# A change to a kernel

A Trainium2 kernel in Tile for eight cores. Each change is traced through the code before it is run; then its result is given, and at the end why.

## The inputs

From the reference program:

~~~python
kernel_name = 'mk_macaron_d2_jaxref_r8_c91a48'
~~~

The reference program's inputs, by name, type and shape, before any split over the cores:

~~~text
L0_attn_x: bfloat16 [2, 1024, 256]
L0_attn_w_qkv: bfloat16 [6144, 256]
L0_attn_w_out: bfloat16 [256, 2048]
L0_ffn_w_gate_up: bfloat16 [2048, 256]
L0_ffn_w_proj: bfloat16 [256, 1024]
L1_attn_W_Q: bfloat16 [256, 256]
L1_attn_W_K: bfloat16 [256, 256]
L1_attn_W_V: bfloat16 [256, 256]
L1_ffn_gate_w: bfloat16 [8, 256]
L1_ffn_gate_b: bfloat16 [8]
L1_ffn_W1: bfloat16 [8, 128, 256]
L1_ffn_W2: bfloat16 [8, 256, 128]
L1_ffn_W3: bfloat16 [8, 128, 256]
L1_ffn_Ws1: bfloat16 [128, 256]
L1_ffn_Ws2: bfloat16 [256, 128]
L1_ffn_Ws3: bfloat16 [128, 256]
~~~

## The kernel

This version passes the check below.

~~~python
import numpy as np
import ml_dtypes
from concourse import mybir, bass
BF = mybir.dt.bfloat16
HF = mybir.dt.float16
F32 = mybir.dt.float32
ACT = mybir.ActivationFunctionType
ALU = mybir.AluOpType
AX = mybir.AxisListType
GROUPS = [list(range(8))]
EPS_LN = 1e-5
EPS_RMS = float(np.finfo(np.float32).eps)
RZ_LO = 1e-30
RZ_HI = 1e25
SCALE = 1.0 / float(np.sqrt(128.0))
def input_shard_spec():
    eight = ("core_a", "core_b", "hbm")
    return {
        "L0_attn_x": ("core_a", ("core_b", "hbm"), None),
        "L0_ffn_w_gate_up": (eight, None),
        "L0_ffn_w_proj": (None, eight),
        "L0_attn_w_out": (None, eight),
        "L1_ffn_W1": (eight, None, None),
        "L1_ffn_W2": (eight, None, None),
        "L1_ffn_W3": (eight, None, None),
    }
def _bf(a):
    return np.ascontiguousarray(np.asarray(a, np.float32)).astype(ml_dtypes.bfloat16)
def _hf(a):
    return np.ascontiguousarray(np.asarray(a, np.float32)).astype(np.float16)
def _rope_tables():
    inv = 1.0 / 10000.0 ** (np.arange(0, 128, 2, dtype=np.float64) / 128)
    f = inv[:, None] * np.arange(1024, dtype=np.float64)[None, :]
    cos = np.concatenate([np.cos(f), np.cos(f)], 0)
    sin = np.concatenate([-np.sin(f), np.sin(f)], 0)
    return _hf(np.stack([cos, sin], 1))
def _xpos_tables():
    j = np.arange(128, dtype=np.float64)
    sv = (2 * j + 0.4 * 256) / (1.4 * 256)
    inv = 1.0 / 10000.0 ** (j / 128)
    n = np.arange(1024, dtype=np.float64)
    ang = inv[:, None] * n[None, :]
    lg = np.log(sv)[:, None] * (n / 64.0)[None, :] + np.log(0.96875) * n[None, :]
    qs, ks = np.exp(lg), np.exp(-lg)
    t = np.stack([np.cos(ang) * qs, np.sin(ang) * qs, np.cos(ang) * ks, np.sin(ang) * ks], 1)
    t = t.reshape(128, 4, 4, 256)
    return _bf(np.stack([t[:, :, r % 4, :] for r in range(8)], 0))
def _small_tables():
    w = np.zeros((8, 128, 4), np.float32)
    for r in range(8):
        for j in range(4):
            w[r, :, j] = 1.0 if j < r % 4 else 0.0
    return w
def kernel(tc, ins, outs):
    nc = tc.nc
    x_in = ins["L0_attn_x"]
    out = outs[0]
    rope_d = nc.inline_tensor(_rope_tables(), name="rope_tab")
    xpos_d = nc.inline_tensor(_xpos_tables(), name="xpos_tab")
    small_d = nc.inline_tensor(_small_tables(), name="small_tab")
    ident_d = nc.inline_tensor(_bf(np.eye(128)), name="ident_tab")
    identh_d = nc.inline_tensor(_hf(np.eye(128)), name="identh_tab")
    causal_d = nc.inline_tensor(_bf(np.triu(np.ones((128, 128)))), name="causal_tab")
    from contextlib import ExitStack
    with ExitStack() as es:
        P = es.enter_context(tc.sbuf_pool(name="persist", bufs=1))
        W = es.enter_context(tc.sbuf_pool(name="work", bufs=2))
        PS = es.enter_context(tc.psum_pool(name="ps", bufs=2))
        def pt(shape, dt, name):
            return P.tile(shape, dt, name=name)
        def ps_s():
            return PS.tile([128, 2, 512], F32, name="ps_s", tag="s", bufs=2)
        def ps_o():
            return PS.tile([128, 512], F32, name="ps_o", tag="o", bufs=2)
        def ps_m():
            return PS.tile([128, 512], F32, name="ps_m", tag="m", bufs=2)
        def ps_t(dt=BF):
            return PS.tile([128, 1024], dt, name="ps_t", tag="m", bufs=2)
        pid_sp = nc.sync.partition_id()
        pid_pe = nc.tensor.partition_id()
        x = pt([128, 2, 256], F32, "x")
        xb = pt([128, 2, 256], BF, "xb")
        nc.sync.dma_start(out=xb[:], in_=x_in[0].rearrange("(t p) d -> p t d", p=128))
        wgu = pt([128, 2, 256], BF, "wgu")
        nc.scalar.dma_start(out=wgu[:], in_=ins["L0_ffn_w_gate_up"][:, :].rearrange("(t p) d -> p t d", p=128))
        wpr = pt([128, 2, 128], BF, "wpr")
        nc.scalar.dma_start(out=wpr[:], in_=ins["L0_ffn_w_proj"][:, :].rearrange("(t p) h -> p t h", p=128))
        identh = pt([128, 128], HF, "identh")
        nc.sync.dma_start(out=identh[:], in_=identh_d[:, :])
        ident = pt([128, 128], BF, "ident")
        nc.sync.dma_start(out=ident[:], in_=ident_d[:, :])
        wqkv = pt([128, 3, 2, 256], BF, "wqkv")
        wq_r = ins["L0_attn_w_qkv"][:, :].rearrange("(s r t p) d -> s r p t d", s=3, r=8, p=128)
        for s_ in range(3):
            nc.sync.dma_start(out=wqkv[:, s_], in_=wq_r[s_, bass.ds(pid_sp, 1)].squeeze(0))
        wo = pt([128, 2, 256], BF, "wo")
        nc.scalar.dma_start(out=wo[:], in_=ins["L0_attn_w_out"][:, :].rearrange("(t p) h -> p t h", p=128))
        w13 = pt([128, 2, 256], BF, "w13")
        nc.scalar.dma_start(out=w13[:, 0, :], in_=ins["L1_ffn_W1"][0])
        nc.scalar.dma_start(out=w13[:, 1, :], in_=ins["L1_ffn_W3"][0])
        w2 = pt([128, 2, 128], BF, "w2")
        nc.scalar.dma_start(out=w2[:], in_=ins["L1_ffn_W2"][0].rearrange("(t p) i -> p t i", p=128))
        rope = pt([128, 2, 1024], HF, "rope")
        nc.sync.dma_start(out=rope[:], in_=rope_d[:, :, :])
        ws13 = pt([128, 2, 256], BF, "ws13")
        nc.sync.dma_start(out=ws13[:, 0, :], in_=ins["L1_ffn_Ws1"][:, :])
        nc.sync.dma_start(out=ws13[:, 1, :], in_=ins["L1_ffn_Ws3"][:, :])
        ws2 = pt([128, 2, 128], BF, "ws2")
        nc.sync.dma_start(out=ws2[:], in_=ins["L1_ffn_Ws2"][:, :].rearrange("(t p) i -> p t i", p=128))
        gw = pt([8, 256], BF, "gw")
        nc.sync.dma_start(out=gw[:], in_=ins["L1_ffn_gate_w"][:, :])
        gbb = pt([128, 8], BF, "gbb")
        nc.sync.dma_start(out=gbb[:], in_=ins["L1_ffn_gate_b"][:].unsqueeze(0).to_broadcast([128, 8]))
        wr = pt([128, 3, 2, 256], BF, "wr")
        for i, n in enumerate(("L1_attn_W_Q", "L1_attn_W_K", "L1_attn_W_V")):
            nc.sync.dma_start(out=wr[:, i], in_=ins[n][:, :].rearrange("(t p) o -> p t o", p=128))
        xpos = pt([128, 4, 256], BF, "xpos")
        nc.sync.dma_start(out=xpos[:], in_=xpos_d[bass.ds(pid_sp, 1)].squeeze(0))
        wm = pt([128, 4], F32, "wm")
        nc.sync.dma_start(out=wm[:], in_=small_d[bass.ds(pid_sp, 1)].squeeze(0))
        causal = pt([128, 128], BF, "causal")
        nc.sync.dma_start(out=causal[:], in_=causal_d[:, :])
        onesb = pt([128, 1], BF, "onesb")
        nc.vector.memset(onesb[:], 1.0)
        onesf = pt([128, 1], F32, "onesf")
        nc.vector.memset(onesf[:], 1.0)
        mhalf = pt([128, 2], F32, "mhalf")
        nc.gpsimd.memset(mhalf[:], -0.5)
        def quant(w, groups, n):
            wg = w.rearrange("p (g k) -> p g k", k=64)
            s = pt([128, groups], F32, f"qs{n}")
            nc.vector.tensor_reduce(out=s[:], in_=wg, axis=AX.X, op=ALU.add, apply_absolute_value=True)
            sb = pt([128, groups], BF, f"qsb{n}")
            nc.vector.tensor_scalar(out=sb[:], in0=s[:], scalar1=1.0 / 64, scalar2=1e-8, op0=ALU.mult, op1=ALU.max)
            th = pt([128, 2, groups], F32, f"qth{n}")
            k = 0.5 + 2.0 ** -9
            nc.vector.tensor_scalar(out=th[:, 0], in0=sb[:], scalar1=k, scalar2=None, op0=ALU.mult)
            nc.vector.tensor_scalar(out=th[:, 1], in0=sb[:], scalar1=-k, scalar2=None, op0=ALU.mult)
            a = pt([128, groups, 64], BF, f"qa{n}")
            b = pt([128, groups, 64], BF, f"qb{n}")
            shp = [128, groups, 64]
            nc.vector.tensor_tensor(out=a[:], in0=wg, in1=th[:, 0].unsqueeze(2).to_broadcast(shp), op=ALU.is_gt)
            nc.vector.tensor_tensor(out=b[:], in0=wg, in1=th[:, 1].unsqueeze(2).to_broadcast(shp), op=ALU.is_lt)
            nc.vector.tensor_tensor(out=a[:], in0=a[:], in1=b[:], op=ALU.subtract)
            nc.vector.tensor_tensor(out=b[:], in0=a[:], in1=sb[:].unsqueeze(2).to_broadcast(shp), op=ALU.mult)
            nc.vector.tensor_tensor(out=b[:], in0=b[:], in1=wg, op=ALU.subtract)
            nc.vector.tensor_tensor(out=b[:], in0=b[:], in1=wg, op=ALU.add)
            return b
        def transposes(blocks, dst, engine="v"):
            p = ps_t()
            for i, blk in enumerate(blocks):
                nc.tensor.transpose(p[:, i * 128:(i + 1) * 128], blk, ident[:])
            src = p[:, : 128 * len(blocks)]
            if engine == "v":
                nc.vector.tensor_copy(dst, src)
            else:
                nc.scalar.copy(dst, src)
        def exchange(dst, src, **kw):
            with tc.collective(replica_groups=GROUPS, shared_outs=[dst], sems=1) as cc:
                inc = cc.remote_dma_broadcast_einops(dst, src, remote_sem=cc.sems[0], **kw)
                cc.wait_inc(cc.sems[0], inc, acquire=[dst])
        AG = dict(repeat="R p f -> S p R f")
        A2A = dict(rearrange="R p (S f) -> S p R f")
        q_gu = quant(wgu[:].rearrange("p t d -> p (t d)"), 8, "gu")
        gu_m = pt([128, 512], BF, "gu_m")
        qg = q_gu[:].rearrange("p g k -> p (g k)")
        transposes([qg[:, t * 256 + dk * 128: t * 256 + dk * 128 + 128] for dk in range(2) for t in range(2)], gu_m[:], "s")
        guT = pt([128, 8, 512], BF, "guT")
        exchange(guT[:], gu_m[:], **AG)
        q_pr = quant(wpr[:].rearrange("p t h -> p (t h)"), 4, "pr")
        pr_m = pt([128, 256], BF, "pr_m")
        qp = q_pr[:].rearrange("p g k -> p (g k)")
        transposes([qp[:, t * 128:(t + 1) * 128] for t in range(2)], pr_m[:], "s")
        prT = pt([128, 8, 256], BF, "prT")
        exchange(prT[:], pr_m[:], **AG)
        def layernorm_T(dst, n):
            for t in range(2):
                st = W.tile([128, 6], F32, name="ln_st")
                nc.vector.bn_stats(out=st[:], in_=x[:, t, :])
                mv = W.tile([128, 2], F32, name="ln_mv")
                nc.vector.bn_aggr(out=mv[:], in_=st[:])
                ve = W.tile([128, 1], F32, name="ln_ve")
                nc.vector.tensor_scalar(out=ve[:], in0=mv[:, 1:2], scalar1=EPS_LN, scalar2=None, op0=ALU.add)
                rs = W.tile([128, 1], F32, name="ln_rs")
                nc.gpsimd.tensor_tensor(out=rs[:], in0=ve[:], in1=mhalf[:, 0:1], op=ALU.pow)
                xn = W.tile([128, 256], HF, name="ln_xn")
                nc.vector.tensor_scalar(out=xn[:], in0=x[:, t, :], scalar1=mv[:, 0:1], scalar2=rs[:], op0=ALU.subtract, op1=ALU.mult)
                p = ps_t(HF)
                for dk in range(2):
                    nc.tensor.transpose(p[:, dk * 128:(dk + 1) * 128], xn[:, dk * 128:(dk + 1) * 128], identh[:])
                nc.vector.tensor_copy(dst[:, :, t * 128:(t + 1) * 128], p[:, :256].rearrange("p (k n) -> p k n", k=2))
        def ffn(n, between=None):
            xnT = W.tile([128, 2, 256], HF, name="xnT")
            layernorm_T(xnT, n)
            res = between() if between else None
            hT = W.tile([128, 8, 256], BF, name="hT", bufs=1)
            hsq = W.tile([128, 8, 256], BF, name="hsq", bufs=1)
            for j2 in range(4):
                ps = ps_s()
                for gu in range(2):
                    for jj in range(2):
                        j = 2 * j2 + jj
                        for dk in range(2):
                            slot = gu * 4 + j // 2
                            lw = guT[:, slot, dk * 256 + (j % 2) * 128: dk * 256 + (j % 2) * 128 + 128]
                            nc.tensor.matmul(ps[:, gu, jj * 256:(jj + 1) * 256], lw, xnT[:, dk, :], start=dk == 0, stop=dk == 1)
                sg = W.tile([128, 512], BF, name="sg")
                nc.scalar.activation(sg[:], ps[:, 0, :], ACT.Silu)
                hv = hT[:, 2 * j2: 2 * j2 + 2, :].rearrange("p a b -> p (a b)")
                nc.vector.tensor_tensor(out=hv, in0=ps[:, 1, :], in1=sg[:], op=ALU.mult)
                nc.scalar.activation(hsq[:, 2 * j2: 2 * j2 + 2, :].rearrange("p a b -> p (a b)"), hv, ACT.Square)
            ss = ps_m()
            y = ps_o()
            for t in range(2):
                for j in range(8):
                    nc.tensor.matmul(y[:, t * 256:(t + 1) * 256], hT[:, j, t * 128:(t + 1) * 128], prT[:, j, :], start=j == 0, stop=j == 7)
            for t in range(2):
                for j in range(8):
                    nc.tensor.matmul(ss[:, t:t + 1], hsq[:, j, t * 128:(t + 1) * 128], onesb[:], start=j == 0, stop=j == 7)
            ms = W.tile([128, 2], F32, name="ms")
            nc.vector.tensor_scalar(out=ms[:], in0=ss[:, 0:2], scalar1=4.0 / 1024, scalar2=4.0 * EPS_RMS, op0=ALU.mult, op1=ALU.add)
            ir = W.tile([128, 2], F32, name="ir")
            nc.gpsimd.tensor_tensor(out=ir[:], in0=ms[:], in1=mhalf[:], op=ALU.pow)
            for t in range(2):
                nc.vector.scalar_tensor_tensor(out=x[:, t, :], in0=y[:, t * 256:(t + 1) * 256], scalar=ir[:, t:t + 1], in1=x[:, t, :], op0=ALU.mult, op1=ALU.add)
            return res
        def prep_rest():
            ex_m = pt([128, 768], BF, "ex_m")
            transposes([w13[:, a, dk * 128:(dk + 1) * 128] for a in range(2) for dk in range(2)] + [w2[:, t, :] for t in range(2)], ex_m[:], "s")
            wo_m = pt([128, 512], BF, "wo_m")
            transposes([wo[:, t, h * 128:(h + 1) * 128] for h in range(2) for t in range(2)], wo_m[:], "s")
            sh = pt([128, 768], BF, "sh")
            transposes([ws13[:, a, dk * 128:(dk + 1) * 128] for a in range(2) for dk in range(2)] + [ws2[:, t, :] for t in range(2)], sh[:], "s")
            qkvT = pt([128, 2, 768], BF, "qkvT")
            for dk in range(2):
                transposes([wqkv[:, s, h, dk * 128:(dk + 1) * 128] for s in range(3) for h in range(2)], qkvT[:, dk, :], "v")
            gwT = pt([128, 2, 8], BF, "gwT")
            p = ps_t()
            for dk in range(2):
                nc.tensor.transpose(p[:, dk * 8:(dk + 1) * 8], gw[:, dk * 128:(dk + 1) * 128], ident[:8, :8])
            nc.vector.tensor_copy(gwT[:].rearrange("p a b -> p (a b)"), p[:, :16])
            return ex_m, wo_m, sh, qkvT, gwT
        nc.vector.tensor_copy(x[:], xb[:])
        ex_m, wo_m, sh, qkvT, gwT = prep_rest()
        exT = pt([128, 8, 768], BF, "exT")
        exchange(exT[:], ex_m[:], **AG)
        woT = pt([128, 8, 512], BF, "woT")
        exchange(woT[:], wo_m[:], **AG)
        ffn(0)
        nc.scalar.preload_act_table(ACT.Exp)
        x0 = pt([128, 2, 256], F32, "x0")
        nc.gpsimd.tensor_copy(x0[:], x[:])
        XTm = pt([128, 2, 256], HF, "XTm")
        layernorm_T(XTm, 1)
        XT = pt([128, 8, 2, 256], HF, "XT")
        exchange(XT[:].rearrange("p r k n -> p r (k n)"), XTm[:].rearrange("p k n -> p (k n)"), **AG)
        qkT = pt([128, 2, 2, 2048], HF, "qkT")
        V = pt([128, 16, 2, 129], HF, "V")
        nc.gpsimd.memset(V[:, :, :, 128:129], 1.0)
        def project_qk(h, b):
            for s in (1, 0):
                raw = W.tile([128, 1024], HF, name="raw", bufs=3)
                ps = ps_s()
                for c in range(2):
                    for dk in range(2):
                        nc.tensor.matmul(
                            ps[:, c, :], qkvT[:, dk, (s * 2 + h) * 128:(s * 2 + h) * 128 + 128],
                            XT[:, 4 * b + 2 * c: 4 * b + 2 * c + 2, dk, :], start=dk == 0, stop=dk == 1)
                nc.scalar.copy(raw[:], ps[:].rearrange("p a b -> p (a b)"))
                swp = W.tile([128, 1024], HF, name="swp", bufs=3)
                nc.sync.dma_start(out=swp[0:64, :], in_=raw[64:128, :])
                nc.sync.dma_start(out=swp[64:128, :], in_=raw[0:64, :])
                dst = qkT[:, s, h, b * 1024:(b + 1) * 1024]
                nc.vector.tensor_tensor(out=dst, in0=raw[:], in1=rope[:, 0, :], op=ALU.mult)
                nc.vector.tensor_tensor(out=swp[:], in0=swp[:], in1=rope[:, 1, :], op=ALU.mult)
                nc.vector.tensor_tensor(out=dst, in0=dst, in1=swp[:], op=ALU.add)
        def project_v(b):
            for q in range(4):
                pv = ps_o()
                for t in range(2):
                    tt = b * 8 + q * 2 + t
                    for dk in range(2):
                        nc.tensor.matmul(pv[:, t * 256:(t + 1) * 256], XT[:, tt // 2, dk, (tt % 2) * 128:(tt % 2) * 128 + 128], qkvT[:, dk, 512:768], start=dk == 0, stop=dk == 1)
                nc.vector.tensor_copy(V[:, b * 8 + q * 2: b * 8 + q * 2 + 2, :, 0:128], pv[:].rearrange("p (a h d) -> p a h d", a=2, h=2))
        OTm = {}
        OT = {}
        for h in range(2):
            for t in range(2):
                OTm[h, t] = pt([128, 1024], HF, f"OTm{h}{t}")
                OT[h, t] = pt([128, 8, 128], HF, f"OT{h}{t}")
        rzall = pt([128, 32], F32, "rzall")
        def unit(h, t, b):
            qv = qkT[:, 0, h, b * 1024:(b + 1) * 1024].rearrange("p (o u n) -> p o u n", o=4, u=2)[:, :, t, :]
            Pt = W.tile([128, 8, 512], BF, name="Pt", bufs=2)
            for j in range(4):
                ps = ps_s()
                for c in range(2):
                    kt = 2 * j + c
                    nc.tensor.matmul(ps[:, c, :], qkT[:, 1, h, b * 1024 + kt * 128: b * 1024 + kt * 128 + 128], qv, start=True, stop=True)
                nc.scalar.activation(Pt[:, 2 * j:2 * j + 2, :].rearrange("p a b -> p (a b)"), ps[:].rearrange("p a b -> p (a b)"), ACT.Exp, scale=SCALE)
            tp = ps_t(HF)
            os = W.tile([128, 4, 128], HF, name="os")
            for g in range(2):
                o = ps_o()
                for qq in range(2):
                    q = 2 * g + qq
                    for kt in range(8):
                        nc.tensor.matmul(o[:, qq * 129:(qq + 1) * 129], Pt[:, kt, q * 128:(q + 1) * 128], V[:, b * 8 + kt, h, :], start=kt == 0, stop=kt == 7)
                ov = o[:, 0:258].rearrange("p (a c) -> p a c", c=129)
                c0 = h * 16 + t * 8 + b * 4 + g * 2
                rz = rzall[:, c0:c0 + 2].unsqueeze(2)
                nc.vector.reciprocal(out=rz, in_=ov[:, :, 128:129])
                nc.vector.tensor_tensor(out=os[:, 2 * g:2 * g + 2, :], in0=ov[:, :, 0:128], in1=rz.to_broadcast([128, 2, 128]), op=ALU.mult)
                for qq in range(2):
                    q = 2 * g + qq
                    nc.tensor.transpose(tp[:, q * 128:(q + 1) * 128], os[:, q, :], identh[:])
            nc.vector.tensor_copy(OTm[h, t][:, b * 512:(b + 1) * 512], tp[:, 0:512])
        def slow_attention():
            for h in range(2):
                for t in range(2):
                    for c in range(8):
                        b = c // 4
                        q0 = c * 256 + t * 128
                        ps = ps_s()
                        for k in range(2):
                            nc.tensor.matmul(ps[:, k, :], qkT[:, 0, h, q0:q0 + 128], qkT[:, 1, h, b * 1024 + k * 512: b * 1024 + k * 512 + 512], start=True, stop=True)
                        pv = ps[:].rearrange("p a b -> p (a b)")
                        mx = W.tile([128, 2], F32, name="sl_mx")
                        nc.vector.tensor_reduce(out=mx[:, 0:1], in_=pv, axis=AX.X, op=ALU.max)
                        nc.vector.tensor_scalar(out=mx[:, 1:2], in0=mx[:, 0:1], scalar1=-SCALE, scalar2=None, op0=ALU.mult)
                        pe = W.tile([128, 2, 512], F32, name="sl_pe", bufs=1)
                        pe_f = pe[:].rearrange("p a b -> p (a b)")
                        nc.scalar.activation(pe_f, pv, ACT.Exp, bias=mx[:, 1:2], scale=SCALE)
                        zz = W.tile([128, 1], F32, name="sl_z")
                        nc.vector.tensor_reduce(out=zz[:], in_=pe_f, axis=AX.X, op=ALU.add)
                        nc.vector.reciprocal(out=zz[:], in_=zz[:])
                        pn = W.tile([128, 1024], HF, name="raw", bufs=3)
                        nc.vector.tensor_scalar(out=pn[:], in0=pe_f, scalar1=zz[:], scalar2=None, op0=ALU.mult)
                        tp = ps_t(HF)
                        for kt in range(8):
                            nc.tensor.transpose(tp[:, kt * 128:(kt + 1) * 128], pn[:, kt * 128:(kt + 1) * 128], identh[:])
                        pT = W.tile([128, 1024], HF, name="swp", bufs=3)
                        nc.scalar.copy(pT[:], tp[:])
                        o = ps_o()
                        for kt in range(8):
                            nc.tensor.matmul(o[:, 0:128], V[:, b * 8 + kt, h, 0:128], pT[:, kt * 128:(kt + 1) * 128], start=kt == 0, stop=kt == 7)
                        nc.vector.tensor_copy(OTm[h, t][:, c * 128:(c + 1) * 128], o[:, 0:128])
                    exchange(OT[h, t][:], OTm[h, t][:], **A2A)
        def outproj(h):
            y = ps_m()
            for t in range(2):
                for s in range(8):
                    nc.tensor.matmul(y[:, t * 256:(t + 1) * 256], OT[h, t][:, s, :], woT[:, s, h * 256:(h + 1) * 256], start=s == 0, stop=s == 7)
            nc.vector.tensor_tensor(out=x[:].rearrange("p t d -> p (t d)"), in0=y[:], in1=x[:].rearrange("p t d -> p (t d)"), op=ALU.add)
        for b in range(2):
            project_qk(0, b)
            project_v(b)
        for t in range(2):
            for b in range(2):
                unit(0, t, b)
                if t == 0:
                    project_qk(1, b)
            exchange(OT[0, t][:], OTm[0, t][:], **A2A)
        for t in range(2):
            for b in range(2):
                unit(1, t, b)
            exchange(OT[1, t][:], OTm[1, t][:], **A2A)
            if t == 0:
                outproj(0)
        nc.scalar.preload_act_table(ACT.Silu)
        outproj(1)
        def softmax_check():
            ok = W.tile([128, 32], F32, name="ok")
            nc.vector.tensor_scalar(out=ok[:], in0=rzall[:], scalar1=RZ_LO, scalar2=None, op0=ALU.is_ge)
            nc.vector.scalar_tensor_tensor(out=ok[:], in0=rzall[:], scalar=RZ_HI, in1=ok[:], op0=ALU.is_le, op1=ALU.mult)
            okm = pt([128, 1], F32, "okm")
            nc.vector.tensor_reduce(out=okm[:], in_=ok[:], axis=AX.X, op=ALU.add)
            okg = pt([128, 8, 1], F32, "okg")
            exchange(okg[:], okm[:], **AG)
            oks = W.tile([128, 1], F32, name="oks")
            nc.vector.tensor_reduce(out=oks[:], in_=okg[:].rearrange("p r c -> p (r c)"), axis=AX.X, op=ALU.add)
            cnt = ps_m()
            nc.tensor.matmul(cnt[0:1, 0:1], oks[:], onesf[:], start=True, stop=True)
            bad = pt([1, 1], mybir.dt.int32, "bad")
            nc.vector.tensor_scalar(out=bad[:], in0=cnt[0:1, 0:1], scalar1=8.0 * 128 * 32 - 0.5, scalar2=None, op0=ALU.is_lt)
            return nc.values_load(bad[0:1, 0:1], min_val=0, max_val=1, skip_runtime_bounds_check_because="comparison result")
        unsafe = ffn(1, softmax_check)
        def moe(n):
            xnT = W.tile([128, 2, 256], HF, name="xnT")
            layernorm_T(xnT, 2 + n)
            lg = ps_m()
            for t in range(2):
                for dk in range(2):
                    nc.tensor.matmul(lg[:, t * 8:(t + 1) * 8], xnT[:, dk, t * 128:(t + 1) * 128], gwT[:, dk, :], start=dk == 0, stop=dk == 1)
            lgs = lg[:, 0:16].rearrange("p (t e) -> p t e", t=2)
            mx = W.tile([128, 2], F32, name="g_mx")
            nc.vector.tensor_reduce(out=mx[:], in_=lgs, axis=AX.X, op=ALU.max)
            sh3 = [128, 2, 8]
            xs = W.tile(sh3, F32, name="g_xs")
            nc.vector.tensor_tensor(out=xs[:], in0=lgs, in1=mx[:].unsqueeze(2).to_broadcast(sh3), op=ALU.subtract)
            th = W.tile(sh3, F32, name="g_th")
            nc.scalar.activation(th[:], xs[:], ACT.Tanh, scale=0.5)
            dn = W.tile(sh3, F32, name="g_dn")
            nc.vector.tensor_scalar(out=dn[:], in0=th[:], scalar1=-1.0, scalar2=1.0, op0=ALU.mult, op1=ALU.add)
            nc.vector.reciprocal(out=dn[:], in_=dn[:])
            ex = W.tile(sh3, F32, name="g_ex")
            nc.vector.scalar_tensor_tensor(out=ex[:], in0=th[:], scalar=1.0, in1=dn[:], op0=ALU.add, op1=ALU.mult)
            sm = W.tile([128, 2], F32, name="g_sm")
            nc.vector.tensor_reduce(out=sm[:], in_=ex[:], axis=AX.X, op=ALU.add)
            nc.vector.reciprocal(out=sm[:], in_=sm[:])
            nc.vector.tensor_tensor(out=ex[:], in0=ex[:], in1=sm[:].unsqueeze(2).to_broadcast(sh3), op=ALU.mult)
            bi = W.tile(sh3, F32, name="g_bi")
            nc.vector.tensor_tensor(out=bi[:], in0=ex[:], in1=gbb[:].unsqueeze(1).to_broadcast(sh3), op=ALU.add)
            dw = W.tile(sh3, BF, name="g_dw")
            for t in range(2):
                m8 = W.tile([128, 8], F32, name="g_m8")
                nc.vector.max(out=m8[:], in_=bi[:, t, :])
                nc.vector.scalar_tensor_tensor(out=dw[:, t, :], in0=bi[:, t, :], scalar=m8[:, 1:2], in1=ex[:, t, :], op0=ALU.is_ge, op1=ALU.mult)
            y = ps_o()
            hs = []
            def second(e2, hT):
                for k, e in enumerate(e2):
                    w2t = exT[:, e, 512:768] if e < 8 else sh[:, 512:768]
                    for t in range(2):
                        nc.tensor.matmul(y[:, t * 256:(t + 1) * 256], hT[:, k, t * 128:(t + 1) * 128], w2t, start=(e == 8 and t == 0), stop=e == 7, skip_group_check=True)
            groups = [(8,), (0, 1), (2, 3), (4, 5), (6, 7)]
            for e2 in groups:
                ps = ps_s()
                ne = len(e2)
                for a in range(2):
                    for k, e in enumerate(e2):
                        src = exT[:, e, :] if e < 8 else sh[:]
                        for dk in range(2):
                            nc.tensor.matmul(ps[:, a, k * 256:(k + 1) * 256], src[:, a * 256 + dk * 128: a * 256 + dk * 128 + 128], xnT[:, dk, :], start=dk == 0, stop=dk == 1)
                sg = W.tile([128, 512], HF, name="sgm")
                nc.scalar.activation(sg[:, :ne * 256], ps[:, 0, :ne * 256], ACT.Silu)
                hT = W.tile([128, 2, 256], HF, name="mhT", bufs=3)
                hv = hT[:, :ne, :].rearrange("p a b -> p (a b)")
                nc.vector.tensor_tensor(out=hv, in0=ps[:, 1, :ne * 256], in1=sg[:, :ne * 256], op=ALU.mult)
                if e2[0] < 8:
                    db = ps_m()
                    for k, e in enumerate(e2):
                        for t in range(2):
                            c0 = k * 256 + t * 128
                            nc.tensor.matmul(db[:, c0:c0 + 128], dw[:, t, e:e + 1].to_broadcast([128, 128]), ident[:], start=True, stop=True)
                    nc.vector.tensor_tensor(out=hv, in0=db[:], in1=hv, op=ALU.mult)
                second(e2, hT)
            for t in range(2):
                nc.vector.scalar_tensor_tensor(out=x[:, t, :], in0=y[:, t * 256:(t + 1) * 256], scalar=0.5, in1=x[:, t, :], op0=ALU.mult, op1=ALU.add)
        moe(0)
        with tc.If(unsafe != 0):
            nc.vector.tensor_copy(x[:], x0[:])
            slow_attention()
            outproj(0)
            outproj(1)
            ffn(1)
            moe(0)
        rxT = W.tile([128, 2, 256], HF, name="xnT")
        layernorm_T(rxT, 3)
        qk = []
        for s in (1, 0):
            ps = ps_s()
            for half in range(2):
                for dk in range(2):
                    nc.tensor.matmul(ps[:, half, 0:256], wr[:, s, dk, half::2], rxT[:, dk, :], start=dk == 0, stop=dk == 1)
            ct, sn = xpos[:, 2 * s, :], xpos[:, 2 * s + 1, :]
            dst = W.tile([128, 2, 256], BF, name=f"rqk{s}", bufs=1)
            t1 = W.tile([128, 2, 256], F32, name="rt1")
            t2 = W.tile([128, 2, 256], F32, name="rt2")
            bc = [128, 2, 256]
            nc.vector.tensor_tensor(out=t1[:], in0=ps[:, :, 0:256], in1=ct.unsqueeze(1).to_broadcast(bc), op=ALU.mult)
            nc.vector.tensor_tensor(out=t2[:], in0=ps[:, :, 0:256], in1=sn.unsqueeze(1).to_broadcast(bc), op=ALU.mult)
            nc.vector.tensor_tensor(out=dst[:, 0], in0=t1[:, 0], in1=t2[:, 1], op=ALU.subtract)
            nc.vector.tensor_tensor(out=dst[:, 1], in0=t1[:, 1], in1=t2[:, 0], op=ALU.add)
            qk.append(dst)
        Kr, Qr = qk
        pv = ps_o()
        for t in range(2):
            for dk in range(2):
                nc.tensor.matmul(pv[:, t * 256:(t + 1) * 256], rxT[:, dk, t * 128:(t + 1) * 128], wr[:, 2, dk, :], start=dk == 0, stop=dk == 1)
        Vr = W.tile([128, 2, 256], BF, name="Vr", bufs=1)
        nc.scalar.copy(Vr[:].rearrange("p a b -> p (a b)"), pv[:])
        Kt = W.tile([128, 2, 2, 128], BF, name="Kt", bufs=1)
        transposes([Kr[:, half, mt * 128:(mt + 1) * 128] for mt in range(2) for half in range(2)], Kt[:].rearrange("p a b c -> p (a b c)"), "s")
        pu = ps_o()
        for half in range(2):
            for mt in range(2):
                nc.tensor.matmul(pu[:, half * 256:(half + 1) * 256], Kt[:, mt, half, :], Vr[:, mt, :], start=mt == 0, stop=mt == 1)
        Um = W.tile([128, 512], BF, name="Um", bufs=1)
        nc.scalar.copy(Um[:], pu[:])
        U = pt([128, 8, 512], BF, "U")
        exchange(U[:], Um[:], **AG)
        pa = ps_s()
        for half in range(2):
            nc.tensor.matmul(pa[:, 0, 0:256], Kr[:, half, 0:128], Qr[:, half, :], start=half == 0, stop=half == 1)
        for half in range(2):
            nc.tensor.matmul(pa[:, 1, 0:128], Kr[:, half, 128:256], Qr[:, half, 128:256], start=half == 0, stop=half == 1)
        at = W.tile([128, 3, 128], BF, name="at", bufs=1)
        nc.vector.tensor_tensor(out=at[:, 0], in0=pa[:, 0, 0:128], in1=causal[:], op=ALU.mult)
        nc.scalar.copy(at[:, 1], pa[:, 0, 128:256])
        nc.vector.tensor_tensor(out=at[:, 2], in0=pa[:, 1, 0:128], in1=causal[:], op=ALU.mult)
        Qm = W.tile([128, 3, 2, 256], BF, name="Qm", bufs=1)
        for j in range(3):
            nc.vector.tensor_scalar(out=Qm[:, j], in0=Qr[:], scalar1=wm[:, j:j + 1], scalar2=None, op0=ALU.mult)
        Us = W.tile([128, 3, 512], BF, name="Us", bufs=1)
        base = nc.sync.snap((pid_sp // 4) * 4)
        nc.sync.dma_start(out=Us[:], in_=U[:, bass.ds(base, 3), :])
        po = ps_o()
        for t in range(2):
            ov = po[:, t * 256:(t + 1) * 256]
            if t == 0:
                nc.tensor.matmul(ov, at[:, 0], Vr[:, 0], start=True, stop=False)
            else:
                nc.tensor.matmul(ov, at[:, 1], Vr[:, 0], start=True, stop=False)
                nc.tensor.matmul(ov, at[:, 2], Vr[:, 1], start=False, stop=False)
            for j in range(3):
                for half in range(2):
                    nc.tensor.matmul(ov, Qm[:, j, half, t * 128:(t + 1) * 128], Us[:, j, half * 256:(half + 1) * 256], start=False, stop=(j == 2 and half == 1))
        nc.vector.tensor_tensor(out=x[:].rearrange("p t d -> p (t d)"), in0=po[:], in1=x[:].rearrange("p t d -> p (t d)"), op=ALU.add)
        moe(1)
        fo = pt([128, 512], BF, "fo")
        nc.vector.tensor_copy(fo[:], x[:].rearrange("p t d -> p (t d)"))
        full = U
        exchange(full[:], fo[:], **AG)
        nc.sync.dma_start(
            out=out[:, :, :].rearrange("b (r t p) d -> p (b r) t d", r=4, t=2, p=128),
            in_=full[:].rearrange("p r (t d) -> p r t d", t=2))
~~~

## The check

Each version is built for the chip and then run in the instruction-level simulator with its race detector on. The run must end, and the outputs must be finite and agree with the reference within bounds. A version can fail by a data race, a semaphore race, a deadlock, NaN or inf, wrong values, a read of memory that it has not written, or a refusal by the build. The simulator fills memory that was never written with NaN and refuses most reads of bytes that still belong to an earlier tile. Tile gives a tile its slot at its first write; tiles of one tag take their slots in the order in which the code first writes them, while other ready work may be reordered; a deadlock over slots is found when the kernel is built.

## Change 1, to the kernel above

~~~diff
--- before.py
+++ after.py
@@ -124,9 +124,15 @@
         nc.vector.memset(onesb[:], 1.0)
         onesf = pt([128, 1], F32, "onesf")
         nc.vector.memset(onesf[:], 1.0)
-        mhalf = pt([128, 2], F32, "mhalf")
-        nc.gpsimd.memset(mhalf[:], -0.5)
-        def quant(w, groups, n):
+        zer = pt([128, 512], BF, "zer")
+        nc.vector.memset(zer[:], 0.0)
+        junk = pt([128, 2], F32, "junk")
+        def warm(n):
+            d = ps_o()
+            for _ in range(n):
+                nc.tensor.matmul(d[:, 0:256], zer[:, 0:128], zer[:, 0:256], start=True, stop=True)
+        def quant(w, groups, n, eng=None):
+            eng = eng or nc.vector
             wg = w.rearrange("p (g k) -> p g k", k=64)
             s = pt([128, groups], F32, f"qs{n}")
             nc.vector.tensor_reduce(out=s[:], in_=wg, axis=AX.X, op=ALU.add, apply_absolute_value=True)
@@ -141,10 +147,10 @@
             shp = [128, groups, 64]
             nc.vector.tensor_tensor(out=a[:], in0=wg, in1=th[:, 0].unsqueeze(2).to_broadcast(shp), op=ALU.is_gt)
             nc.vector.tensor_tensor(out=b[:], in0=wg, in1=th[:, 1].unsqueeze(2).to_broadcast(shp), op=ALU.is_lt)
-            nc.vector.tensor_tensor(out=a[:], in0=a[:], in1=b[:], op=ALU.subtract)
-            nc.vector.tensor_tensor(out=b[:], in0=a[:], in1=sb[:].unsqueeze(2).to_broadcast(shp), op=ALU.mult)
-            nc.vector.tensor_tensor(out=b[:], in0=b[:], in1=wg, op=ALU.subtract)
-            nc.vector.tensor_tensor(out=b[:], in0=b[:], in1=wg, op=ALU.add)
+            eng.tensor_tensor(out=a[:], in0=a[:], in1=b[:], op=ALU.subtract)
+            eng.tensor_tensor(out=b[:], in0=a[:], in1=sb[:].unsqueeze(2).to_broadcast(shp), op=ALU.mult)
+            eng.tensor_tensor(out=b[:], in0=b[:], in1=wg, op=ALU.subtract)
+            eng.tensor_tensor(out=b[:], in0=b[:], in1=wg, op=ALU.add)
             return b
         def transposes(blocks, dst, engine="v"):
             p = ps_t()
@@ -167,31 +173,33 @@
         transposes([qg[:, t * 256 + dk * 128: t * 256 + dk * 128 + 128] for dk in range(2) for t in range(2)], gu_m[:], "s")
         guT = pt([128, 8, 512], BF, "guT")
         exchange(guT[:], gu_m[:], **AG)
-        q_pr = quant(wpr[:].rearrange("p t h -> p (t h)"), 4, "pr")
-        pr_m = pt([128, 256], BF, "pr_m")
+        q_pr = quant(wpr[:].rearrange("p t h -> p (t h)"), 4, "pr", nc.gpsimd)
+        po_m = pt([128, 768], BF, "po_m")
         qp = q_pr[:].rearrange("p g k -> p (g k)")
-        transposes([qp[:, t * 128:(t + 1) * 128] for t in range(2)], pr_m[:], "s")
-        prT = pt([128, 8, 256], BF, "prT")
-        exchange(prT[:], pr_m[:], **AG)
-        def layernorm_T(dst, n):
-            for t in range(2):
+        transposes([qp[:, t * 128:(t + 1) * 128] for t in range(2)], po_m[:, 0:256], "s")
+        transposes([wo[:, t, h * 128:(h + 1) * 128] for h in range(2) for t in range(2)], po_m[:, 256:768], "s")
+        prwoT = pt([128, 8, 768], BF, "prwoT")
+        exchange(prwoT[:], po_m[:], **AG)
+        prT, woT = prwoT[:, :, 0:256], prwoT[:, :, 256:768]
+        def layernorm_T(dst, upd=None):
+            for t in range(2):
+                if upd:
+                    upd(t)
                 st = W.tile([128, 6], F32, name="ln_st")
                 nc.vector.bn_stats(out=st[:], in_=x[:, t, :])
                 mv = W.tile([128, 2], F32, name="ln_mv")
                 nc.vector.bn_aggr(out=mv[:], in_=st[:])
-                ve = W.tile([128, 1], F32, name="ln_ve")
-                nc.vector.tensor_scalar(out=ve[:], in0=mv[:, 1:2], scalar1=EPS_LN, scalar2=None, op0=ALU.add)
                 rs = W.tile([128, 1], F32, name="ln_rs")
-                nc.gpsimd.tensor_tensor(out=rs[:], in0=ve[:], in1=mhalf[:, 0:1], op=ALU.pow)
+                nc.gpsimd.tensor_scalar(out=rs[:], in0=mv[:, 1:2], scalar1=EPS_LN, scalar2=-0.5, op0=ALU.add, op1=ALU.pow)
                 xn = W.tile([128, 256], HF, name="ln_xn")
                 nc.vector.tensor_scalar(out=xn[:], in0=x[:, t, :], scalar1=mv[:, 0:1], scalar2=rs[:], op0=ALU.subtract, op1=ALU.mult)
                 p = ps_t(HF)
                 for dk in range(2):
                     nc.tensor.transpose(p[:, dk * 128:(dk + 1) * 128], xn[:, dk * 128:(dk + 1) * 128], identh[:])
                 nc.vector.tensor_copy(dst[:, :, t * 128:(t + 1) * 128], p[:, :256].rearrange("p (k n) -> p k n", k=2))
-        def ffn(n, between=None):
+        def ffn(n, upd=None, between=None):
             xnT = W.tile([128, 2, 256], HF, name="xnT")
-            layernorm_T(xnT, n)
+            layernorm_T(xnT, upd)
             res = between() if between else None
             hT = W.tile([128, 8, 256], BF, name="hT", bufs=1)
             hsq = W.tile([128, 8, 256], BF, name="hsq", bufs=1)
@@ -213,22 +221,22 @@
             y = ps_o()
             for t in range(2):
                 for j in range(8):
+                    nc.tensor.matmul(ss[:, t:t + 1], hsq[:, j, t * 128:(t + 1) * 128], onesb[:], start=j == 0, stop=j == 7)
+                for j in range(8):
                     nc.tensor.matmul(y[:, t * 256:(t + 1) * 256], hT[:, j, t * 128:(t + 1) * 128], prT[:, j, :], start=j == 0, stop=j == 7)
-            for t in range(2):
-                for j in range(8):
-                    nc.tensor.matmul(ss[:, t:t + 1], hsq[:, j, t * 128:(t + 1) * 128], onesb[:], start=j == 0, stop=j == 7)
-            ms = W.tile([128, 2], F32, name="ms")
-            nc.vector.tensor_scalar(out=ms[:], in0=ss[:, 0:2], scalar1=4.0 / 1024, scalar2=4.0 * EPS_RMS, op0=ALU.mult, op1=ALU.add)
-            ir = W.tile([128, 2], F32, name="ir")
-            nc.gpsimd.tensor_tensor(out=ir[:], in0=ms[:], in1=mhalf[:], op=ALU.pow)
-            for t in range(2):
-                nc.vector.scalar_tensor_tensor(out=x[:, t, :], in0=y[:, t * 256:(t + 1) * 256], scalar=ir[:, t:t + 1], in1=x[:, t, :], op0=ALU.mult, op1=ALU.add)
-            return res
+            irs = []
+            for t in range(2):
+                ms = W.tile([128, 1], F32, name="ms")
+                nc.vector.tensor_scalar(out=ms[:], in0=ss[:, t:t + 1], scalar1=4.0 / 1024, scalar2=4.0 * EPS_RMS, op0=ALU.mult, op1=ALU.add)
+                ir = W.tile([128, 1], F32, name="ir", bufs=4)
+                nc.gpsimd.tensor_scalar(out=ir[:], in0=ms[:], scalar1=-0.5, scalar2=None, op0=ALU.pow)
+                irs.append(ir)
+            def update(t):
+                nc.vector.scalar_tensor_tensor(out=x[:, t, :], in0=y[:, t * 256:(t + 1) * 256], scalar=irs[t][:], in1=x[:, t, :], op0=ALU.mult, op1=ALU.add)
+            return update, res
         def prep_rest():
             ex_m = pt([128, 768], BF, "ex_m")
             transposes([w13[:, a, dk * 128:(dk + 1) * 128] for a in range(2) for dk in range(2)] + [w2[:, t, :] for t in range(2)], ex_m[:], "s")
-            wo_m = pt([128, 512], BF, "wo_m")
-            transposes([wo[:, t, h * 128:(h + 1) * 128] for h in range(2) for t in range(2)], wo_m[:], "s")
             sh = pt([128, 768], BF, "sh")
             transposes([ws13[:, a, dk * 128:(dk + 1) * 128] for a in range(2) for dk in range(2)] + [ws2[:, t, :] for t in range(2)], sh[:], "s")
             qkvT = pt([128, 2, 768], BF, "qkvT")
@@ -239,19 +247,19 @@
             for dk in range(2):
                 nc.tensor.transpose(p[:, dk * 8:(dk + 1) * 8], gw[:, dk * 128:(dk + 1) * 128], ident[:8, :8])
             nc.vector.tensor_copy(gwT[:].rearrange("p a b -> p (a b)"), p[:, :16])
-            return ex_m, wo_m, sh, qkvT, gwT
-        nc.vector.tensor_copy(x[:], xb[:])
-        ex_m, wo_m, sh, qkvT, gwT = prep_rest()
+            return ex_m, sh, qkvT, gwT
+        nc.scalar.copy(x[:], xb[:])
+        ex_m, sh, qkvT, gwT = prep_rest()
         exT = pt([128, 8, 768], BF, "exT")
-        exchange(exT[:], ex_m[:], **AG)
-        woT = pt([128, 8, 512], BF, "woT")
-        exchange(woT[:], wo_m[:], **AG)
-        ffn(0)
-        nc.scalar.preload_act_table(ACT.Exp)
+        warm(30)
+        upd, _ = ffn(0)
+        warm(26)
         x0 = pt([128, 2, 256], F32, "x0")
+        XTm = pt([128, 2, 256], HF, "XTm")
+        layernorm_T(XTm, upd)
+        nc.scalar.activation(junk[:, 0:1], XTm[:, 0, 0:1], ACT.Exp, scale=0.0)
         nc.gpsimd.tensor_copy(x0[:], x[:])
-        XTm = pt([128, 2, 256], HF, "XTm")
-        layernorm_T(XTm, 1)
+        warm(50)
         XT = pt([128, 8, 2, 256], HF, "XT")
         exchange(XT[:].rearrange("p r k n -> p r (k n)"), XTm[:].rearrange("p k n -> p (k n)"), **AG)
         qkT = pt([128, 2, 2, 2048], HF, "qkT")
@@ -351,7 +359,9 @@
             for t in range(2):
                 for s in range(8):
                     nc.tensor.matmul(y[:, t * 256:(t + 1) * 256], OT[h, t][:, s, :], woT[:, s, h * 256:(h + 1) * 256], start=s == 0, stop=s == 7)
-            nc.vector.tensor_tensor(out=x[:].rearrange("p t d -> p (t d)"), in0=y[:], in1=x[:].rearrange("p t d -> p (t d)"), op=ALU.add)
+            def update(t):
+                nc.vector.tensor_tensor(out=x[:, t, :], in0=y[:, t * 256:(t + 1) * 256], in1=x[:, t, :], op=ALU.add)
+            return update
         for b in range(2):
             project_qk(0, b)
             project_v(b)
@@ -360,15 +370,21 @@
                 unit(0, t, b)
                 if t == 0:
                     project_qk(1, b)
+            if t == 1:
+                exchange(exT[:], ex_m[:], **AG)
             exchange(OT[0, t][:], OTm[0, t][:], **A2A)
         for t in range(2):
             for b in range(2):
                 unit(1, t, b)
             exchange(OT[1, t][:], OTm[1, t][:], **A2A)
             if t == 0:
-                outproj(0)
-        nc.scalar.preload_act_table(ACT.Silu)
-        outproj(1)
+                u = outproj(0)
+                u(0)
+                u(1)
+        nc.scalar.activation(junk[:, 1:2], OTm[1, 1][:, 512:513], ACT.Silu, scale=0.0)
+        warm(12)
+        upd = outproj(1)
+        warm(20)
         def softmax_check():
             ok = W.tile([128, 32], F32, name="ok")
             nc.vector.tensor_scalar(out=ok[:], in0=rzall[:], scalar1=RZ_LO, scalar2=None, op0=ALU.is_ge)
@@ -384,10 +400,11 @@
             bad = pt([1, 1], mybir.dt.int32, "bad")
             nc.vector.tensor_scalar(out=bad[:], in0=cnt[0:1, 0:1], scalar1=8.0 * 128 * 32 - 0.5, scalar2=None, op0=ALU.is_lt)
             return nc.values_load(bad[0:1, 0:1], min_val=0, max_val=1, skip_runtime_bounds_check_because="comparison result")
-        unsafe = ffn(1, softmax_check)
-        def moe(n):
+        upd, unsafe = ffn(1, upd, softmax_check)
+        warm(26)
+        def moe(n, upd):
             xnT = W.tile([128, 2, 256], HF, name="xnT")
-            layernorm_T(xnT, 2 + n)
+            layernorm_T(xnT, upd)
             lg = ps_m()
             for t in range(2):
                 for dk in range(2):
@@ -445,18 +462,22 @@
                             nc.tensor.matmul(db[:, c0:c0 + 128], dw[:, t, e:e + 1].to_broadcast([128, 128]), ident[:], start=True, stop=True)
                     nc.vector.tensor_tensor(out=hv, in0=db[:], in1=hv, op=ALU.mult)
                 second(e2, hT)
-            for t in range(2):
+            def update(t):
                 nc.vector.scalar_tensor_tensor(out=x[:, t, :], in0=y[:, t * 256:(t + 1) * 256], scalar=0.5, in1=x[:, t, :], op0=ALU.mult, op1=ALU.add)
-        moe(0)
+            return update
+        def both(u):
+            u(0)
+            u(1)
+        both(moe(0, upd))
         with tc.If(unsafe != 0):
             nc.vector.tensor_copy(x[:], x0[:])
             slow_attention()
-            outproj(0)
-            outproj(1)
-            ffn(1)
-            moe(0)
+            both(outproj(0))
+            upd, _ = ffn(1, outproj(1))
+            both(moe(0, upd))
+        warm(20)
         rxT = W.tile([128, 2, 256], HF, name="xnT")
-        layernorm_T(rxT, 3)
+        layernorm_T(rxT)
         qk = []
         for s in (1, 0):
             ps = ps_s()
@@ -490,6 +511,7 @@
         nc.scalar.copy(Um[:], pu[:])
         U = pt([128, 8, 512], BF, "U")
         exchange(U[:], Um[:], **AG)
+        warm(16)
         pa = ps_s()
         for half in range(2):
             nc.tensor.matmul(pa[:, 0, 0:256], Kr[:, half, 0:128], Qr[:, half, :], start=half == 0, stop=half == 1)
@@ -516,8 +538,10 @@
             for j in range(3):
                 for half in range(2):
                     nc.tensor.matmul(ov, Qm[:, j, half, t * 128:(t + 1) * 128], Us[:, j, half * 256:(half + 1) * 256], start=False, stop=(j == 2 and half == 1))
-        nc.vector.tensor_tensor(out=x[:].rearrange("p t d -> p (t d)"), in0=po[:], in1=x[:].rearrange("p t d -> p (t d)"), op=ALU.add)
-        moe(1)
+        warm(20)
+        def update_r(t):
+            nc.vector.tensor_tensor(out=x[:, t, :], in0=po[:, t * 256:(t + 1) * 256], in1=x[:, t, :], op=ALU.add)
+        both(moe(1, update_r))
         fo = pt([128, 512], BF, "fo")
         nc.vector.tensor_copy(fo[:], x[:].rearrange("p t d -> p (t d)"))
         full = U
~~~

### Trace

1. Hunks in order.
- `mhalf` goes. `zer` [128,512] BF, `junk` [128,2] F32 and `warm(n)` arrive; `warm` takes a tile of PSUM tag "o" (bufs=2). `quant` gets an `eng` parameter.
- The last four `quant` operations use `eng`; the "pr" call passes `nc.gpsimd`.
- `pr_m`/`wo_m` merge into `po_m` [128,768], `prT`/`woT` into `prwoT` [128,8,768] with one exchange. `layernorm_T` takes `upd`; rs is a Pool `tensor_scalar` add then pow.
- `ffn` reorders the ss and y matmuls, makes ms/ir per t, and returns `update`.
- `prep_rest` loses `wo_m`; x is copied by ScalarE; the `exT` exchange moves out; warms and a dummy Exp arrive; `x0` moves.
- `outproj` returns `update`. The `exT` exchange lands before that of `OT[0,1]`. A dummy Silu and more warms arrive.
- `moe(n, upd)` returns `update`; `both`; the If body is rewired; warms follow.
- `update_r` replaces the final retention add.

2. Removed names. `mhalf` was read in `layernorm_T` and `ffn`; both lines are replaced. `wo_m` and `pr_m` fed only their transposes, exchanges and the tuple, which is now `return ex_m, sh, qkvT, gwT` and unpacked into four names. `woT` is read in `outproj` and `prT` in `ffn`; both are bound by `prT, woT = prwoT[:, :, 0:256], prwoT[:, :, 256:768]` earlier. No name dangles.

3. Who fills `po_m`? Columns 0:256 come from two transposes of `qp`, 256:768 from four blocks of `wo`, in the order `for h in range(2) for t in range(2)` that `wo_m` had. 256+512=768, all written before `exchange(prwoT[:], po_m[:], **AG)`. In `outproj`, `woT[:, s, h * 256:(h + 1) * 256]` for h=1 is prwoT columns 512:768, the blocks with h=1. In `ffn`, `prT[:, j, :]` is 256 columns. `wo` arrives by its `nc.scalar.dma_start`, earlier in the code. The layout matches.

4. Is Pool legal for the moved `quant` operations? Operands `a`, `b`, `sb`, `wg` are all SBUF BF tiles; none is PSUM, which the Trainium skill's PSUM page forbids to GpSimd. Add, subtract and mult are elementwise, and each of `a*sb`, `b-wg`, `b+wg` is rounded to BF on output as before. In-place `out=b[:], in0=b[:]` uses identical addresses. Each core works on its own 16 partitions, so consecutive Pool instructions exchange no data across cores. Closed.

5. `nc.gpsimd.tensor_scalar(out=rs[:], in0=mv[:, 1:2], scalar1=EPS_LN, scalar2=-0.5, op0=ALU.add, op1=ALU.pow)` computes (var+eps)^-0.5, as `ve` followed by pow did. `mv` is SBUF. For ir, `in0=ms[:]` is SBUF; ss in PSUM is read by VectorE into ms first. Pow on Pool already ran as a tensor_tensor; whether the immediate form is accepted is not something the Trainium skill says, and no printed line speaks against it.

6. Does the new order of matmuls break the accumulation bits? For t=0: eight into ss[:,0:1], then eight into y[:,0:256]; then t=1 into ss[:,1:2] and y[:,256:512]. Start at j=0 of t=1 clears the bits of the whole bank × quadrants, as the skill's PSUM page states, but not the data; group t=0 had finished at j=7. ss (tag m) and y (tag o) are separate banks. ms for t=0 comes in the code after all the PE writes, and Tile orders any same-bank pair of engines within a tile. No sum is lost.

7. Tag "o", two slots, with y now held across `warm`. First trip: `warm(30)` d0; `ffn(0)` y1; `warm(26)` d2; then `layernorm_T(XTm, upd)` reads y1; `warm(50)` d3; pv tiles follow. When d2 is first written, live tiles are at most y1 and d0, and d0 needs only its own matmuls to end. d3 needs the end of d2 or of y1; y1's readers `upd(0)`, `upd(1)` need irs from ss and x, not d3. Middle trip: `ffn(1)` y, `warm(26)` d, then in `moe` the updates, and moe's y is first written in `second((8,), hT)`, after the updates in code. Last: po, `warm(20)` d, `moe(1, update_r)` reads po in its layernorm before its own y. No cycle forms.

8. Tag "m", two slots, with outproj's y held. `upd = outproj(1)` writes y; `warm(20)` is tag o. In `ffn(1, upd, ...)`: `upd(0)` reads y, p0 takes the second slot; `upd(1)` reads y for the last time, then p1 needs a slot. Could p1 wait for something behind itself? p0 is released by its copy into dst and y by `upd(1)`, both earlier in code. cnt, then ss, come later. Inside the If, `ffn(1, outproj(1))` evaluates outproj first and runs the same sequence, and `both(outproj(0))` has finished with its tile. `moe` takes lg after layernorm; by then ss has been read by ms. Closed.

9. The tag "ir", bufs=4: two per ffn, read by the next layernorm's updates. ffn(0)'s pair is read before ffn(1) makes two more, and the If's pair reuses released ones. ms has bufs=2 and is read at once.

10. Are updates applied once each, before x is read? ffn(0): in `layernorm_T(XTm, upd)`; `x0` is copied after, so it holds x after ffn(0) as before. outproj(0): `u(0)`, `u(1)`. outproj(1): in ffn(1)'s layernorm. ffn(1): in moe's. moe: `both(...)` after its layernorm, so y is complete. `update_r`: in moe(1)'s layernorm, t=0 then t=1. For each t the update writes only x[:, t, :] and bn_stats reads that slice afterwards. In the If, x is restored from x0, both outprojs, ffn and moe each apply once. Closures bind per call (`y`, `irs`), so rebinding `upd` changes nothing.

11. The dummy activations: `XTm[:, 0, 0:1]` is written for t=0 by layernorm's copy. `OTm[1, 1][:, 512:513]` is written by unit(1,1,1), whose columns are `b * 512:(b + 1) * 512` = 512:1024. With scale 0.0 the results are exp(0)=1 and silu(0)=0; junk columns 0 and 1 are distinct and unread. Does losing `preload_act_table` leave a wrong table? The skill's ScalarE page says the compiler back end puts a load before each activation that needs one, so it does not.

12. `warm` reads zer, memset to 0.0 and fully written, columns 0:256. The output d[:,0:256] is 1024 bytes in one bank, start and stop both true. Nothing reads d, so no stale value can escape.

13. The moved `exchange(exT[:], ex_m[:], **AG)`: ex_m is written in `prep_rest`, a persistent tile of its own. First reader of exT is `moe(0, upd)`, later in code than the exchange at h=0, t=1. The branch is a Python constant, so all eight cores issue the same order. Each exchange opens its own `tc.collective` and has a `wait_inc` on its `cc.sems[0]` with `acquire=[dst]`. No mixed increments appear.

14. Space: po_m 1536 = 512+1024 and prwoT 12288 = 4096+8192, so growth is about 1 KiB from zer. PSUM stays 4+2+2 banks. Growth is small.

15. Weighing: no fault was found. The riskiest access is the late read of y by `update` while `warm` uses the same tag; it closes because `upd(t)` in `layernorm_T` precedes the next held tile of that tag and d waits on nothing else. The residual doubt is the Pool immediate pow. The forecast is that the version passes.

Verdict before the run: it passes the check (chance of passing: 86 in 100).

### Result

The version was refused by the build.

~~~text
AssertionError: tensor_scalar on nc.gpsimd: op0=add and op1=pow must each be one of bypass, add, subtract, mult, max, min, is_equal, is_gt, is_ge, is_le, is_lt, the Pool engine's TENSOR_SCALAR op set (neuron-cc: NCC_IXCG966 "Instruction engine check failed (Pool)"; a bit-vector op pair is a Vector-engine-only form there, NCC_IBIR766). not_equal and the bit-vector ops run on nc.vector.tensor_scalar; divide, pow, mod and abs_max on neither engine's tensor_scalar
~~~

## Trying a fix

The message refuses a tensor_scalar on nc.gpsimd whose pair is op0=add, op1=pow. That pair belongs to the change's rs line in layernorm_T, with scalar1=EPS_LN and scalar2=-0.5. The Pool op set listed there has no pow, and pow, it adds, runs on neither engine's tensor_scalar, so moving the line to nc.vector would not help. Step 5 computed the right value but left the immediate form open. The change's ir line in ffn, with op0=ALU.pow, makes the same slip and would be refused next. Both need the inverse root in a form that builds: the passing kernel ran pow as a Pool tensor_tensor against mhalf, filled with -0.5. So mhalf returns, one column wide, EPS_LN is added by VectorE into ve, and ir keeps its per-t shape.

~~~diff
--- before.py
+++ after.py
@@ -125,4 +125,6 @@
         onesf = pt([128, 1], F32, "onesf")
         nc.vector.memset(onesf[:], 1.0)
+        mhalf = pt([128, 1], F32, "mhalf")
+        nc.gpsimd.memset(mhalf[:], -0.5)
         zer = pt([128, 512], BF, "zer")
         nc.vector.memset(zer[:], 0.0)
@@ -191,5 +193,7 @@
                 nc.vector.bn_aggr(out=mv[:], in_=st[:])
                 rs = W.tile([128, 1], F32, name="ln_rs")
-                nc.gpsimd.tensor_scalar(out=rs[:], in0=mv[:, 1:2], scalar1=EPS_LN, scalar2=-0.5, op0=ALU.add, op1=ALU.pow)
+                ve = W.tile([128, 1], F32, name="ln_ve")
+                nc.vector.tensor_scalar(out=ve[:], in0=mv[:, 1:2], scalar1=EPS_LN, scalar2=None, op0=ALU.add)
+                nc.gpsimd.tensor_tensor(out=rs[:], in0=ve[:], in1=mhalf[:], op=ALU.pow)
                 xn = W.tile([128, 256], HF, name="ln_xn")
                 nc.vector.tensor_scalar(out=xn[:], in0=x[:, t, :], scalar1=mv[:, 0:1], scalar2=rs[:], op0=ALU.subtract, op1=ALU.mult)
@@ -230,5 +234,5 @@
                 nc.vector.tensor_scalar(out=ms[:], in0=ss[:, t:t + 1], scalar1=4.0 / 1024, scalar2=4.0 * EPS_RMS, op0=ALU.mult, op1=ALU.add)
                 ir = W.tile([128, 1], F32, name="ir", bufs=4)
-                nc.gpsimd.tensor_scalar(out=ir[:], in0=ms[:], scalar1=-0.5, scalar2=None, op0=ALU.pow)
+                nc.gpsimd.tensor_tensor(out=ir[:], in0=ms[:], in1=mhalf[:], op=ALU.pow)
                 irs.append(ir)
             def update(t):
~~~

Both pow operations take the Pool tensor_tensor form that the passing kernel built, with all operands [128, 1] F32 in SBUF. The small tiles mhalf and ve stood there before, so space hardly changes. The other Pool operations of the change are add, subtract and mult in quant. The residual risk is a fault hidden behind the refusal, in the held PSUM tiles or the moved exchange; steps 7, 8 and 13 find none, so passing is likely. Chance of passing: 86 in 100.

The patched version passed the check.

The run confirms that the Pool `tensor_tensor` power builds in both places and that the rest of the change passes the check; the patched version was not run on a chip. The patch cures the fault for the check. It gives up only the fused `tensor_scalar` power: `mhalf`, `ve` and a separate add return. The edit for `ir`, like the one for `rs`, was not tested alone.

## Why change 1 failed

The deciding rule is that a legal operator set belongs to one instruction on one engine, and it comes from the build's message. Before the change, both powers kept to a form that builds, a Pool `tensor_tensor` with its exponent in a tile. In `layernorm_T`, VectorE did the add as a separate instruction, so no power was ever asked of a `tensor_scalar`.

On a chip. The build refuses this version, so no program exists and nothing reaches a chip.

The trace in hindsight. Step 5 went wrong. It noted that "Pow on Pool already ran as a tensor_tensor", left the immediate form open, and then rested on the lack of any printed line against it. A power that builds as a `tensor_tensor` gives no support for the `tensor_scalar` form. The printed diff gave a warning: the passing code kept a whole tile, `mhalf`, with a memset, only to feed a `tensor_tensor` power, and spent a separate VectorE add before it in `layernorm_T`.

Step 2 is right that no name dangles, but it treated the loss of `mhalf` only as a question of names and did not ask about its use: the tile carried the exponent for the only form of the power shown to build. The forecast in step 15 was wrong. The step did name the immediate power as the residual doubt, but ranked the late read of `y` as riskier. The patched version keeps that late read and passes, which agrees with steps 7 and 8.

To carry over. When a change moves an operator to another instruction or another engine, such as a Pool `tensor_tensor` with a constant tile folded into a `tensor_scalar` with an immediate, check the operator against the set accepted there; a `pow` that builds as `tensor_tensor` says nothing about it.
